# A change to a kernel

A Trainium2 kernel in raw Bass. Each change is traced through the code before it is run; then its result is given, and at the end why.

## The inputs

From the reference program:

~~~python
kernel_name = 'mk_seq_preln_d1_jaxref_r8_e99c20'
~~~

The reference program's inputs, by name, type and shape:

~~~text
L0_attn_hidden_size: float32 [2, 1024, 512]
L0_attn_Wq_c: float32 [192, 512]
L0_attn_bq_c: float32 [192]
L0_attn_Wq_up: float32 [6144, 192]
L0_attn_bq_up: float32 [6144]
L0_attn_Wkv_c: float32 [128, 512]
L0_attn_bkv_c: float32 [128]
L0_attn_Wkv_up: float32 [8192, 64]
L0_attn_bkv_up: float32 [8192]
L0_attn_Wo: float32 [512, 128]
L0_attn_bo: float32 [512]
L0_ffn_k0: bool [512, 512]
L0_ffn_s0: float32 []
L0_ffn_k1: bool [512, 512]
L0_ffn_s1: float32 []
L0_ffn_k2: bool [512, 512]
L0_ffn_s2: float32 []
~~~

## The kernel

This version passes the check below. Parts that the changes do not touch are left out, as marked.

~~~python
from contextlib import ExitStack
import numpy as np
import concourse.bass as bass
from concourse import mybir
F32 = mybir.dt.float32
F32R = mybir.dt.float32r
F16 = mybir.dt.float16
U8 = mybir.dt.uint8
I32 = mybir.dt.int32
ACT = mybir.ActivationFunctionType
ALU = mybir.AluOpType
AX = mybir.AxisListType
ds = bass.ds
P = 128
NH = 32
NOPE, ROPE, VH = 128, 64, 128
QHEAD = NOPE + ROPE
QL, KVL = 192, 64
QB = QL - P
HID = 512
KT = HID // P
BATCH, SEQ = 2, 1024
TOK = BATCH * SEQ
TT = TOK // P
BLK = 512
NB = TOK // BLK
UN = BLK // P
# ... lines 28 to 30 left out
SCALE = float(1.0 / np.sqrt(QHEAD))
# ... lines 32 to 38 left out
HG = 4
LIFT = float(12 * np.log(2.0))
NORM_MAX = 23.0
TINY = 1e-30
def f32(ap):
    return ap.bitcast(F32)
def prepare(nc, dram, keep):
    with ExitStack() as ctx:
        sb = lambda n, s, d=F32: ctx.enter_context(nc.sbuf_tensor(n, s, d))
        ps = lambda n: ctx.enter_context(nc.psum_tensor(n, [P, 512], F32))
        sem = lambda n: ctx.enter_context(nc.semaphore(n))
        raw = [sb(f"raw{i}", [P, HG, R_N]) for i in range(2)]
        full = sb("w_full", [P, HG, 2, P])
        split = [sb(f"w_split{i}", [P, HG, 3, P], F32R) for i in range(2)]
        wcA, wcB, bqk, bqr = (sb(n, [P, NH]) for n in ("wcA", "wcB", "bqk", "bqr"))
        wcAH, wcAL, wcBHL = (sb(n, [P, NH], F32R) for n in ("wcAH", "wcAL", "wcBHL"))
        scales = sb("scales", [P, HG, 2, ROPE])
        x_all = sb("x_all", [P, TT, HID])
        xn, xnH, xnL = keep["x0"], keep["w0"], sb("xnL", [P, KT, BLK], F32R)
# ... lines 58 to 66 stand in the diff
        kvf, qaf, qbf = sb("kvf", [P, BLK]), sb("qaf", [P, BLK]), sb("qbf", [P, BLK])
        psA, psB, psC = ps("psA"), ps("psB"), ps("psC")
        psT = [ps("psT0"), ps("psT1")]
        psN = ps("psN")
        psE, psF = ps("psE"), ps("psF")
        raw_in = [sem(f"raw_in{i}") for i in range(2)]
        split_out = [sem(f"split_out{i}") for i in range(2)]
        x_half = sem("x_half")
        bias_in, w_in, x_in, absorbed, emptied, rope_done, half_done, split_done, const = (
            sem(n) for n in ("bias_in", "w_in", "x_in", "absorbed", "emptied", "rope_done", "half_done", "split_done", "const"))
        stats, std_done, rstd_done, xn_ready, xn_used, xnH_ready, xnL_ready, wlH_ready, wlL_ready = (
            sem(n) for n in ("stats_p", "std_done", "rstd_done", "xn_ready", "xn_used", "xnH_ready", "xnL_ready",
# ... lines 79 to 90 stand in the diff
        block = ctx.enter_context(nc.Block())
        def turns(eng, head, turn):
            head(0)
            with eng.Fori(0, NB - 1) as n:
                turn(n, n + 1)
            turn(NB - 1, None)
        @block.gpsimd
        def _(pool):
            for free in (emptied, proj_out, latent_low, n_out, split_done, xn_used, xnL_ready, xnL_ready, *split_out):
                pool.sem_inc(free, 1)
            nc.gpsimd.memset(ident[:], 0.0).then_inc(const, 1)
# ... lines 102 to 108 stand in the diff
            nc.gpsimd.tensor_tensor(wlL[:], wl[:], f32(wlH[:]), ALU.subtract).then_inc(wlL_ready, 1)
            def scale_rope(n, i):
                pool.wait_ge(raw_in[i], 16 * n + 16)
                pool.wait_ge(split_done, 2 * n + i + 1)
                nc.gpsimd.tensor_tensor(full[:, :, :, KVL:P], raw[i][:, :, R_QR:R_N].rearrange("p h (s c) -> p h s c", s=2),
                                        scales[:], ALU.mult).then_inc(rope_done, 1)
            def low_latents(n, which):
                tok = ds(n * BLK, BLK)
# ... lines 117 to 123 stand in the diff
                low_latents(n, range(3))
                scale_rope(n, 1)
            scale_rope(NB - 1, 0)
            low_latents(NB - 1, (0,))
            scale_rope(NB - 1, 1)
            low_latents(NB - 1, (1, 2))
        @block.sync
        def _(sp):
            def load(g, i):
                sp.dma_start(raw[i][:], dram["raw"][g].rearrange("p (h c) -> p h c", h=HG)).then_inc(raw_in[i], 16)
            def load_x(n):
                sp.wait_ge(x_in, 16 * n)
                sp.dma_start(x_all[:, UN * n:UN * (n + 1), :],
                             dram["x"][n * BLK:(n + 1) * BLK, :].rearrange("(t p) d -> p t d", p=P)).then_inc(x_in, 16)
# ... lines 138 to 140 left out
            for half, loaded in enumerate((x_half, x_in)):
                sp.dma_start(x_all[:, 2 * half:2 * half + 2, :],
                             dram["x"][2 * half * P:2 * (half + 1) * P, :].rearrange("(t p) d -> p t d", p=P)).then_inc(loaded, 16)
            sp.dma_start(wl[:], dram["wlT"].rearrange("(k p) c -> p k c", p=P)).then_inc(w_in, 16)
            sp.dma_start(pb[:], dram["pb"]).then_inc(w_in, 16)
# ... lines 146 to 166 left out
        def _(pe):
            mm = nc.tensor.matmul
            def turned(n, tiles):
                for t in tiles:
                    pe.wait_ge(xnL_ready, UN * n + t + 1)
                    pe.wait_ge(xn_ready, UN * n + t + 1)
                    for k in range(KT):
                        last = nc.tensor.transpose(psT[t % 2][:, k * P:(k + 1) * P], xn[:, t, k * P:(k + 1) * P], ident[:])
                    last.then_inc(xn_used, 1)
            def project(n, which):
                if 0 in which:
                    pe.wait_ge(xnL_ready, UN * n + UN + 2)
                    pe.wait_ge(proj_out, 3 * n + 1)
                for j in which:
                    out, c = (psA, psB, psC)[j], slice(j * P, (j + 1) * P)
                    for k in range(KT):
                        mm(out[:], wlH[:, k, c], xnH[:, k, :], start=(k == 0), stop=False)
                        mm(out[:], wlH[:, k, c], xnL[:, k, :], start=False, stop=False)
                        last = mm(out[:], wlL[:, k, c], xnH[:, k, :], start=False, stop=(k == KT - 1))
                    last.then_inc(proj_done, 1)
            def absorb(n, i):
                pe.wait_ge(raw_in[i], 16 * n + 16)
                pe.wait_ge(emptied, 2 * n + i + 1)
                for h in range(HG):
                    right = raw[i][:, h, R_WK:R_WK + W]
                    mm(vA[:, h, :], raw[i][:, h, 0:P], right, start=True, stop=True)
# ... lines 193 to 213 stand in the diff
                    project(n, (2,))
                else:
                    project(n, range(3))
                    turned(nxt, (0, 1))
                    absorb(n, 0)
                pe.wait_ge(n_out, n + 1)
                pe.wait_ge(proj_out, 3 * n + 2)
# ... lines 221 to 227 left out
            mm(psA[0:NH, 0:1], bqk[:], ones[:], start=True, stop=True).then_inc(bsum_done, 1)
            banks = (psT[0], psT[1], psE, psF)
            for n in range(NB):
                tok, out = slice(n * BLK, (n + 1) * BLK), banks[n][0:NH, :]
                pe.wait_ge(latent_low, 3 * n + 4)
                mm(out, wcAH[:], keep["qaH"][:, tok], start=True, stop=False)
                mm(out, wcAH[:], keep["qaL"][:, tok], start=False, stop=False)
# ... lines 235 to 240 stand in the diff
                    last = nc.tensor.transpose(psA[:, t * NH:(t + 1) * NH], cT[:, t * P:(t + 1) * P], ident[0:NH, 0:NH])
            last.then_inc(c_done, 1)
        @block.scalar
        def _(act):
            def deviation(n):
                act.wait_ge(stats, 2 * UN * n + 2 * UN)
                nc.scalar.activation(std[:], mv[:, :, 1], ACT.Sqrt, bias=eps[:]).then_inc(std_done, 1)
# ... lines 248 to 252 left out
            def read_absorbed(n, i):
                g = 2 * n + i
                act.wait_ge(absorbed, g + 1)
                act.wait_ge(split_done, g + 1)
                heads = ds(g * HG, HG)
                nc.scalar.activation(full[:, :, 0, 0:KVL], vA[:, :, 0:KVL], ACT.Copy, scale=SCALE)
                nc.scalar.activation(full[0:QB, :, 1, 0:KVL], vB[0:QB, :, 0:KVL], ACT.Copy, scale=SCALE)
                nc.scalar.activation(wcA[:, heads], vA[:, :, KVL], ACT.Copy, scale=SCALE)
                nc.scalar.activation(wcB[0:QB, heads], vB[0:QB, :, KVL], ACT.Copy, scale=SCALE)
# ... lines 262 to 283 stand in the diff
                act.wait_ge(n_out, n + 1)
                act.wait_ge(latent_low, 3 * n + 1)
                if nxt is not None:
                    read_projected(n, range(3))
# ... lines 288 to 299 left out
            nc.scalar.activation(bsum[0:NH, :], psA[0:NH, 0:1], ACT.Copy).then_inc(bsum_out, 1)
            act.wait_ge(bsum_out, 1)
            for n, out in enumerate((psT[0], psT[1], psE, psF)):
                act.wait_ge(cT_done, n + 1)
                nc.scalar.activation(cT[:, n * BLK:(n + 1) * BLK], out[0:NH, :], ACT.Identity,
                                     bias=bsum[0:NH, :]).then_inc(cT_out, 1)
        @block.vector
        def _(dve):
            v = nc.vector
            def norm(n):
                rows = lambda t: x_all[:, ds(UN * n + t, 1), :].rearrange("p o d -> p (o d)")
# ... lines 311 to 321 left out
                v.reciprocal(rstd[:], std[:]).then_inc(rstd_done, 1)
                dve.wait_ge(rstd_done, n + 1)
                dve.wait_ge(xn_used, UN * n + 1)
                for t in range(UN):
                    v.tensor_scalar(xn[:, t, :], rows(t), mv[:, t, 0:1], rstd[:, t:t + 1],
                                    ALU.subtract, ALU.mult).then_inc(xn_ready, 1)
            def low_turned(n, tiles):
                for t in tiles:
                    dve.wait_ge(xnH_ready, UN * n + t + 1)
                    at = (slice(None), slice(None), slice(t * P, (t + 1) * P))
                    v.tensor_tensor(xnL[at], psT[t % 2][:].rearrange("p (k c) -> p k c", k=KT), f32(xnH[at]),
                                    ALU.subtract).then_inc(xnL_ready, 1)
            def split_absorbed(n, i):
                g = 2 * n + i
                heads = ds(g * HG, HG)
                dve.wait_ge(raw_in[i], 16 * n + 16)
                v.scalar_tensor_tensor(out=bqk[:, heads], in0=raw[i][:, :, R_BK], scalar=SCALE,
                                       in1=raw[i][:, :, R_BQ], op0=ALU.mult, op1=ALU.mult)
                dve.wait_ge(rope_done, g + 1)
# ... lines 341 to 346 stand in the diff
                v.tensor_tensor(low, full[:, :, 0, :], f32(high), ALU.subtract)
# ... lines 348 to 374 stand in the diff
                if nxt is not None:
                    low_turned(nxt, (0, 1))
                split_absorbed(n, 0)
                if nxt is not None:
# ... lines 379 to 384 stand in the diff
                    dve.wait_ge(wc_high, 2)
                    v.tensor_tensor(wcAL[:], wcA[:], f32(wcAH[:]), ALU.subtract)
                    v.tensor_tensor(wcBHL[QB:P, :], wcB[0:QB, :], f32(wcBHL[0:QB, :]), ALU.subtract).then_inc(wc_ready, 1)
                dve.wait_ge(n_done, n + 1)
                four = psN[:, 0:UN * KVL].rearrange("p (u c) -> p u c", u=UN)
                kvn = keep["kvn"][:, ds(UN * n, UN), :]
                v.tensor_copy(kvn[:, :, 0:KVL], four).then_inc(n_high, 1)
# ... lines 392 to 399 stand in the diff
            v.tensor_scalar(keep["c_lift"][:].rearrange("p (n h u) -> p n u h", n=NB, h=NH),
                            psA[:].rearrange("p (n u h) -> p n u h", n=NB, h=NH), LIFT, None, ALU.add)
def event(g, k):
    return 8 * g + k - 3
def attention(nc, dram, keep):
    with ExitStack() as ctx:
        sb = lambda n, s, d=F32: ctx.enter_context(nc.sbuf_tensor(n, s, d))
        sem = lambda n: ctx.enter_context(nc.semaphore(n))
        weff, weff_in = keep["weff"], keep["weff_in"]
# ... lines 409 to 416 stand in the diff
        wvs = sb("wv_scaled", [P, VH])
# ... lines 418 to 424 stand in the diff
        X = ctx.enter_context(nc.psum_tensor("X", [P, 2, BLK], F32))
        O = ctx.enter_context(nc.psum_tensor("O", [P, BLK], F32))
        V = ctx.enter_context(nc.psum_tensor("V", [P, BLK], F32))
        wv_in = [sem(f"wv_in{i}") for i in range(2)]
        row_in = [sem(f"row_in{i}") for i in range(2)]
# ... lines 430 to 440 stand in the diff
        def steps(eng, body, after=2):
            for b in range(NB):
                for h in (0, 1):
                    body(b * NH + h, b, h, h)
                with eng.Fori(1, NH // 2 - 1) as pair:
                    for par in range(2):
# ... lines 447 to 451 left out
        def exists(g):
            return not isinstance(g, int) or 0 <= g < NG
# ... lines 454 to 456 left out
        def _(sp):
            def load(g, weights, par):
                sp.wait_ge(q_filled, g - 1)
                sp.dma_start(f32(weff[par][:].rearrange("p t c -> p (t c)")), weights).then_inc(weff_in[par], 16)
            two_on = dram["weff_h"][2:NH]
            sp.dma_start(bv[:], dram["bv"]).then_inc(bv_in, 16)
            sp.dma_start(keep["x0"][:], dram["x"][0:BLK, :].rearrange("(t p) d -> p t d", p=P)).then_inc(ffn_in, 16)
# ... lines 464 to 468 left out
            def body(g, b, h, par):
                if exists(g + 2):
                    load(g + 2, two_on[h] if not isinstance(g, int) else dram["weff_h"][(h + 2) % NH], par)
                if exists(g - 1):
                    last = 1 - par
# ... lines 474 to 480 left out
        def _(pool):
            copied = sem("wv_copied")
            nc.gpsimd.memset(ones[:], 1.0).then_inc(ones_set, 1)
            nc.gpsimd.memset(unit[:], 1.0).then_inc(ones_set, 1)
            pool.wait_ge(ones_set, 2)
            nc.gpsimd.tensor_scalar(unit[:], unit[:], keep["inv"][:], None, ALU.mult).then_inc(ones_set, 1)
            pool.wait_ge(ones_set, 3)
            def ahead(b):
                row, row2 = keep["row"], keep["row2"]
                if b == 1:
# ... lines 491 to 493 left out
                    nc.gpsimd.affine_select(out=row[:], in_=row[:], compare_op=ALU.is_ge, fill=INH, base=EXC - 1,
                                            pattern=[[-P, KT]], channel_multiplier=-1).then_inc(row_ready, 1)
                    pool.wait_ge(row_ready, 2)
                    nc.gpsimd.tensor_scalar(row2[:, :, 0], row[:], 2.0, None, ALU.mult)
                    nc.gpsimd.tensor_scalar(row2[:, :, 1], row[:], -1.0, None, ALU.mult)
                if b == 2:
                    pool.wait_ge(ffn_in, 16 * 9)
                    nc.gpsimd.tensor_scalar(keep["w0"][:], keep["flags"][:, 0], 2.0, -1.0, ALU.mult, ALU.add)
                if b == 3:
# ... lines 503 to 508 stand in the diff
                    pool.wait_ge(onorm_low, g - 2)
                    ahead(b)
                if exists(g):
                    if not isinstance(g, int) or g >= 2:
                        pool.wait_ge(wv_split, g - 1)
                    pool.dma_start(wv[par][:], dram["wv"][h]).then_inc(wv_in[par], 16)
                if exists(g - 1):
# ... lines 516 to 519 left out
                    nc.gpsimd.tensor_tensor(wvH[i][:], wv[i][:], unit[:], ALU.mult).then_inc(copied, 1)
                    nc.gpsimd.tensor_tensor(wvs[:], wv[i][:], unit[:], ALU.mult).then_inc(copied, 1)
                    nc.gpsimd.tensor_tensor(wvHL[i][0:KVL, :], wv[i][0:KVL, :], unit[0:KVL, :], ALU.mult)
                    pool.wait_ge(copied, 2 * g)
                    nc.gpsimd.tensor_tensor(wvHL[i][KVL:P, :], wvs[KVL:P, :], f32(wvH[i][KVL:P, :]),
                                            ALU.subtract).then_inc(wv_split, 1)
                if exists(g - 2):
                    if not isinstance(g, int) or exists(g - 1):
                        pool.wait_ge(wv_split, g)
                    pool.wait_ge(row_in[par], 16 * turns(g - 2, par))
                    pool.wait_ge(o_out, g - 1)
# ... lines 531 to 534 left out
                    nc.gpsimd.tensor_tensor(turned(onormH[:]), turned(osum[:]), row, ALU.mult).then_inc(onorm_high, 1)
                    nc.gpsimd.tensor_tensor(turned(onorm[0:KVL, :]), turned(osum[0:KVL, :]), row[0:KVL],
                                            ALU.mult).then_inc(onorm_high, 1)
                    pool.wait_ge(onorm_high, 2 * g - 2)
                    nc.gpsimd.tensor_tensor(turned(onormLH[KVL:P, :]), turned(osum[0:KVL, :]), row[0:KVL],
                                            ALU.mult).then_inc(onorm_ready, 1)
# ... lines 541 to 546 stand in the diff
            mm = nc.tensor.matmul
            def project_queries(nxt, b, i):
                pe.wait_ge(weff_in[i], 16 * turns(nxt, i))
                tok = slice(b * BLK, (b + 1) * BLK)
                w = weff[i]
                mm(O[:], w[:, 0, :], keep["qaH"][:, tok], start=True, stop=False)
# ... lines 553 to 555 left out
                mm(O[:], w[:, 2, :], keep["qbL"][:, tok], start=False, stop=True).then_inc(q_filled, 1)
            def transposes(g, k, unit):
                if not isinstance(g, int) or event(g, k) > 2:
                    pe.wait_ge(low_out, event(g, k) - 2)
                for j in range(4):
                    tile = 4 * (k % 2) + j
                    last = nc.tensor.transpose(X[:, k % 2, j * P:(j + 1) * P], prob[unit][:, tile * P:(tile + 1) * P], ident[:])
                last.then_inc(x_filled, 1)
            project_queries(0, 0, 0)
            def body(g, b, h, par):
                on, one, two = exists(g), exists(g - 1), exists(g - 2)
                batch = ((g - 1) // NH if isinstance(g, int) else b) // 2
                def scores(u):
# ... lines 569 to 573 left out
                    for c in range(2):
# ... lines 575 to 578 left out
                        last = mm(out, qeL[par][:, q], keep["kvTH"][:, keys], start=False, stop=True)
# ... lines 580 to 583 left out
                def pv_low():
                    for kt in range(KEYT):
                        half = slice(kt % 2 * KVL, (kt % 2 + 1) * KVL)
# ... lines 587 to 589 left out
                def next_queries():
                    if not isinstance(g, int) or g >= 2:
                        pe.wait_ge(o_out, g - 1)
                    project_queries(g + 1, (g + 1) // NH if isinstance(g, int) else b, 1 - par)
                for u in range(UN):
# ... lines 595 to 602 left out
                    if u == 1 and isinstance(g, int) and g == NG:
                        pe.wait_ge(vsum_out, 1)
                        pe.wait_ge(ffn_in, 16 * 9)
                        for t in range(UN):
                            mm(projection[t], keep["vsum"][:, t * P:(t + 1) * P], keep["wo"][:],
# ... lines 608 to 614 stand in the diff
                        pv_high(4, 5)
                    if u == 2 and one:
                        pv_high(5, KEYT)
                    if u == 2 and two:
                        pe.wait_ge(wv_split, g - 1)
# ... lines 620 to 622 left out
                        mm(V[:], wvHL[par][:], onormLH[:], start=False, stop=isinstance(h, int) and h == 1).then_inc(wv_done, 1)
# ... lines 624 to 635 left out
        def _(act):
            def high(g, k, unit, p):
                act.wait_ge(x_filled, event(g, k))
                part = 4 * (k % 2)
                nc.scalar.activation(PTH[p][:, part:part + 4, unit * P:(unit + 1) * P],
# ... lines 641 to 647 stand in the diff
                def exp(head, u, i):
# ... lines 649 to 654 stand in the diff
                        if not isinstance(g, int) or g >= 3:
                            act.wait_ge(onorm_ready, g - 2)
                        act.wait_ge(pv_done, g - 1)
                        nc.scalar.activation(osum[:], O[:], ACT.Copy).then_inc(o_out, 1)
                    if u == 1 and on and exists(g + 1):
                        high_q(g + 1, h + 1 if not isinstance(g, int) else (h + 1) % NH, 1 - par)
# ... lines 661 to 667 left out
                if isinstance(g, int) and g == NG + 1:
                    act.wait_ge(row_ready, 1)
                    act.wait_ge(stats0, 2 * UN)
                    nc.scalar.activation(keep["std0"][:], keep["mv0"][:, :, 1], ACT.Sqrt,
                                         bias=keep["eps4"][:]).then_inc(std0_done, 1)
            steps(act, body)
        @block.vector
        def _(dve):
            v = nc.vector
            def low(g, k, unit, p):
                dve.wait_ge(high_out, event(g, k))
                part = 4 * (k % 2)
# ... lines 680 to 690 stand in the diff
                    col = par * UN + u
                    dve.wait_ge(scores_ready, 4 * g + u + 1)
                    v.reduce_max(mx[:, col:col + 1], S[:, u % 2, :], AX.X).then_inc(max_ready, 1)
                def negated(u):
                    col = par * UN + u
# ... lines 696 to 703 stand in the diff
                        if not isinstance(g, int) or g >= 3:
                            dve.wait_ge(recip_out, 16 * (g - 2))
# ... lines 706 to 713 stand in the diff
                            dve.wait_ge(projected0, t + 1)
                            v.tensor_tensor(keep["x0"][:, t, :], projection[t], keep["x0"][:, t, :], ALU.add).then_inc(summed0, 1)
                    if u == 2 and isinstance(g, int) and g == NG + 1:
                        dve.wait_ge(summed0, UN)
                        for t in range(UN):
                            v.bn_stats(keep["st0"][:, t, :], keep["x0"][:, t, :]).then_inc(stats0, 1)
                        dve.wait_ge(stats0, UN)
                        for t in range(UN):
                            v.bn_aggr(keep["mv0"][:, t, :], keep["st0"][:, t, :]).then_inc(stats0, 1)
                    if u == 3 and isinstance(h, int) and h == 1 and b:
                        dve.wait_ge(wv_done, b * NH)
                        v.tensor_copy(keep["vsum"][:, (b - 1) * BLK:b * BLK], V[:]).then_inc(vsum_out, 1)
# ... lines 726 to 731 left out
                if isinstance(g, int) and g == NG + 1:
                    dve.wait_ge(std0_done, 1)
                    v.reciprocal(keep["rstd0"][:], keep["std0"][:])
            steps(dve, body)
def feed_forward(nc, dram, keep):
    with ExitStack() as ctx:
        sb = lambda n, s, d=F32: ctx.enter_context(nc.sbuf_tensor(n, s, d))
        ps = lambda n: ctx.enter_context(nc.psum_tensor(n, [P, 512], F32))
        sem = lambda n: ctx.enter_context(nc.semaphore(n))
# ... lines 741 to 750 left out
        L = [ps(f"L{i}") for i in range(4)]
        C = [ps(f"C{i}") for i in range(4)]
# ... lines 753 to 758 left out
        ident = keep["ident"]
# ... lines 760 to 778 left out
        def _(pool):
# ... lines 780 to 783 left out
            for n in range(1, NB):
                if n < 3:
                    for k in range(KT):
                        last = nc.gpsimd.tensor_scalar(w[n][:, k, :], flags[:, n, k, :], row2[:, k, 0:1], row2[:, k, 1:2],
# ... lines 788 to 790 left out
                for t in range(UN * n, UN * (n + 1)):
                    last = nc.gpsimd.tensor_tensor(x1[:, t, :], x1[:, t, :], bo[:], ALU.add)
                last.then_inc(x_bo, 1)
        @block.tensor
        def _(pe):
            mm = nc.tensor.matmul
# ... lines 797 to 800 left out
            def turn(n):
                pe.wait_ge(normed, UN * n + UN)
                for k in range(KT):
                    for t in range(UN):
                        last = nc.tensor.transpose(C[k][:, t * P:(t + 1) * P], xn2[:, t, k * P:(k + 1) * P], ident[:])
                    last.then_inc(turned, 1)
            def hidden(layer, ready, base, free=None):
                for m in range(KT):
# ... lines 809 to 811 left out
                    for k in range(KT):
# ... lines 813 to 815 left out
                        last = mm(L[m][:], w[layer][:, k, cols], aL[layer][:, k, :], start=False, stop=(k == KT - 1))
                    last.then_inc(layers_done, 1)
            head = turn
            def tail(n, nxt):
# ... lines 820 to 827 left out
                for t in range(UN):
                    tok = slice(t * P, (t + 1) * P)
                    for k in range(KT):
# ... lines 831 to 833 left out
                        last = mm(L[t][:], aL[2][:, k, tok], w[2][:, k, :], start=False, stop=(k == KT - 1))
# ... lines 835 to 837 left out
        def _(act):
# ... lines 839 to 843 left out
            def high(n):
# ... lines 845 to 847 left out
            def relu(n, layer):
                for m in range(KT):
# ... lines 850 to 854 left out
                    nc.scalar.activation(aH[layer + 1][:, m, :], L[m][:], ACT.Relu,
                                         scale=sc2[:, layer:layer + 1]).then_inc(relu_done, 1)
# ... lines 857 to 872 left out
        def _(dve):
# ... lines 874 to 910 left out
            def tail(n, nxt):
# ... lines 912 to 918 left out
                for t in range(UN):
                    dve.wait_ge(layers_done, 3 * KT * n + 2 * KT + t + 1)
                    v.scalar_tensor_tensor(out=y[:, t, :], in0=L[t][:], scalar=sc[:, 2:3],
                                           in1=x1[:, ds(UN * n + t, 1), :].rearrange("p o d -> p (o d)"),
                                           op0=ALU.mult, op1=ALU.add).then_inc(y_done, 1)
            turns(dve, head, tail)
def layer(nc, dram):
    with ExitStack() as ctx:
        sb = lambda c, n, s, d=F32: c.enter_context(nc.sbuf_tensor(n, s, d))
        keep = {"ident": sb(ctx, "ident", [P, P]), "vsum": sb(ctx, "vsum", [P, TOK])}
# ... lines 929 to 935 left out
        }
        with ExitStack() as inner:
            keep |= {
                "weff": [sb(inner, f"weff{i}", [P, 3, P], F32R) for i in range(2)],
# ... lines 940 to 947 stand in the diff
            }
            prepare(nc, dram, keep)
            attention(nc, dram, keep)
        feed_forward(nc, dram, keep)
def laid_out(a):
# ... lines 953 to 958 left out
    raw = np.concatenate([wq[:, :NOPE], wkv[:, :NOPE], bkv[:, :NOPE, None], bq[:, :NOPE, None],
                          wq[:, NOPE:].transpose(0, 2, 1)[:, 0:P],
                          wq[:, NOPE:].transpose(0, 2, 1)[:, np.r_[P:QL, P:QL]]], axis=2)
    wvT = wkv[:, NOPE:].transpose(0, 2, 1)
    bqc = t("bq_c")
    out = {
        "x": t("hidden_size").reshape(TOK, HID),
# ... lines 966 to 972 stand in the diff
    for j in range(3):
        out[f"k{j}"] = np.asarray(a[f"L0_ffn_k{j}"])
        out[f"s{j}"] = np.asarray(a[f"L0_ffn_s{j}"]).reshape(1)
    return {n: np.ascontiguousarray(v) for n, v in out.items()}
# ... lines 977 to 990 left out
~~~

## The check

Each version is built for the chip and then run in the instruction-level simulator with its race detector on. The run must end, and the outputs must be finite and agree with the reference within bounds. A version can fail by a data race, a semaphore race, a deadlock, NaN or inf, wrong values, a read of memory that it has not written, or a refusal by the build. The simulator fills memory that was never written with NaN and refuses most reads of bytes that still belong to an earlier tile. The race detector takes semaphore waits and drains, with what follows from them, as order. Queue order serves between TensorE's matmuls and transposes, except in the row-tile case below; on another engine it does not order a compute instruction's write after an earlier compute instruction's read, whatever the distance. It also counts as data races, when nothing orders them, two engines on one PSUM bank and 32-partition quadrant, reads included; two matmuls from different row tiles of one tiling mode into one bank and quadrant; and two Pool instructions in which different Q7 cores both read or both write the same 16 partitions, the cores being counted from each operand's start partition. A wait on an engine's compute instruction covers its earlier compute instructions. Most reads of SBUF or PSUM bytes last written under another tensor's name are refused, padding included.

## Change 1, to the kernel above

~~~diff
--- before.py
+++ after.py
@@ -58,9 +58,12 @@
         cT = xn[0:NH].rearrange("p t d -> p (t d)")
         wl = sb("w_latent", [P, KT, 3 * P])
         wlH, wlL = sb("w_latentH", [P, KT, 3 * P], F32R), sb("w_latentL", [P, KT, 3 * P], F32R)
-        pb = sb("proj_bias", [P, 4])
-        wabs, bound, pbabs = sb("w_abs", [P, KT, P]), sb("kv_bound", [P, 1]), sb("kv_bias_abs", [P, 1])
-        power, scale, diag = sb("kv_power", [P, 1]), sb("kv_scale", [P, 1]), sb("kv_diag", [KVL, KVL])
+        pb, pbabs = sb("proj_bias", [P, 3]), sb("proj_bias_abs", [P, 3])
+        wabs, bound = sb("w_abs", [P, KT, 3 * P]), sb("latent_bound", [P, 3])
+        power, scale, kbias, kinv = (sb(n, [P, 1]) for n in ("kv_power", "kv_scale", "kv_bias", "kv_inverse"))
+        wmax, wtop, reach = sb("w_max", [P, NH // HG, 2]), sb("w_top", [P, 2]), sb("q_reach", [P, 2])
+        btop, term, top, qpower = (sb(n, [P, 1]) for n in ("beff_top", "term_bound", "term_top", "q_power"))
+        ones_all = sb("ones_all", [P, P])
         st, mv = sb("st", [P, UN, 6]), sb("mv", [P, UN, 2])
         std, rstd = sb("std", [P, UN]), sb("rstd", [P, UN])
         eps, ones, spare, bsum = (sb(n, [P, 1]) for n in ("eps", "ones", "spare_p", "bqk_sum"))
@@ -79,12 +82,16 @@
                              "wlH_ready", "wlL_ready"))
         proj_done, proj_out, latent_low, n_done, n_high, n_out = (
             sem(n) for n in ("proj_done", "proj_out", "latent_low", "n_done", "n_high", "n_out"))
-        wabs_ready, bound_done, bound_out, power_out, scale_out, diag_ready = (
-            sem(n) for n in ("wabs_ready", "bound_done", "bound_out", "power_out", "scale_out", "diag_ready"))
+        wabs_ready, bound_done, bound_out, power_out, scale_out, k_scaled = (
+            sem(n) for n in ("wabs_ready", "bound_done", "bound_out", "power_out", "scale_out", "k_scaled"))
+        qbound_done, q_step, reach_done, term_turned, top_spread = (
+            sem(n) for n in ("qbound_done", "q_step", "reach_done", "term_turned", "top_spread"))
         wc_high, wc_ready, bsum_done, bsum_out, cT_done, cT_out, c_done = (
             sem(n) for n in ("wc_high", "wc_ready", "bsum_done", "bsum_out", "cT_done", "cT_out", "c_done"))
         groups = NH // HG
         W = 66
+        B0 = UN * KVL
+        REACH, TERM, TOP = 3, 6, 7
         vA = psE[:, 0:HG * W].rearrange("p (h c) -> p h c", c=W)
         vB = psF[:, 0:HG * W].rearrange("p (h c) -> p h c", c=W)
         ident = keep["ident"]
@@ -102,7 +109,9 @@
             nc.gpsimd.memset(ones[:], 1.0).then_inc(const, 1)
             nc.gpsimd.memset(eps[:], EPS).then_inc(const, 1)
             nc.gpsimd.memset(scales[:], SCALE).then_inc(const, 1)
-            pool.wait_ge(const, 4)
+            nc.gpsimd.memset(ones_all[:], 1.0).then_inc(const, 1)
+            nc.gpsimd.memset(wmax[:], 0.0).then_inc(const, 1)
+            pool.wait_ge(const, 6)
             nc.gpsimd.affine_select(out=ident[:], in_=ident[:], compare_op=ALU.not_equal, fill=1.0, base=0,
                                     pattern=[[-1, P]], channel_multiplier=1).then_inc(const, 1)
             pool.wait_ge(wlH_ready, 1)
@@ -117,7 +126,8 @@
                 for j in which:
                     src, rows, part = ((kvf, P, "kvT"), (qaf, P, "qa"), (qbf, P, "qb"))[j]
                     pool.wait_ge(proj_out, 3 * n + j + 2)
-                    nc.gpsimd.tensor_tensor(keep[part + "L"][0:rows, tok], src[0:rows, :], f32(keep[part + "H"][0:rows, tok]),
+                    high = keep[part + "H"][0:rows, tok]
+                    nc.gpsimd.tensor_tensor(keep[part + "L"][0:rows, tok], src[0:rows, :], high if j == 0 else f32(high),
                                             ALU.subtract).then_inc(latent_low, 1)
             with pool.Fori(0, NB - 1) as n:
                 scale_rope(n, 0)
@@ -193,21 +203,26 @@
                     last = mm(vB[:, h, :], raw[i][:, h, P:R_BK], right, start=True, stop=True)
                 last.then_inc(absorbed, 1)
             def head(n):
-                pe.wait_ge(const, 5)
+                pe.wait_ge(const, 7)
                 turned(n, range(UN))
-                pe.wait_ge(wabs_ready, 2)
+                pe.wait_ge(wabs_ready, 1)
                 for k in range(KT):
-                    last = mm(psN[:, UN * KVL:UN * KVL + 1], wabs[:, k, :], ones[:], start=(k == 0), stop=(k == KT - 1))
+                    last = mm(psN[:, B0:B0 + 1], wabs[:, k, 0:P], ones[:], start=(k == 0), stop=(k == KT - 1))
                 last.then_inc(bound_done, 1)
                 pe.wait_ge(wlL_ready, 1)
             def turn_back(n):
-                pe.wait_ge(diag_ready, 1)
                 for u in range(UN):
-                    last = mm(psN[:, u * KVL:(u + 1) * KVL], kvf[0:KVL, u * P:(u + 1) * P], diag[:], start=True, stop=True)
+                    last = nc.tensor.transpose(psN[:, u * KVL:(u + 1) * KVL], kvf[0:KVL, u * P:(u + 1) * P], ident[0:KVL, 0:KVL])
                 last.then_inc(n_done, 1)
             def turn(n, nxt):
                 if nxt is None:
                     project(n, (0,))
+                    pe.wait_ge(wabs_ready, 3)
+                    for c in (1, 2):
+                        for k in range(KT):
+                            last = mm(psN[:, B0 + c:B0 + c + 1], wabs[:, k, c * P:(c + 1) * P], ones[:], start=(k == 0),
+                                      stop=(k == KT - 1))
+                    last.then_inc(qbound_done, 1)
                     absorb(n, 0)
                     project(n, (1,))
                     absorb(n, 1)
@@ -235,6 +250,14 @@
                 mm(out, wcAL[:], keep["qaH"][:, tok], start=False, stop=False)
                 mm(out, wcBHL[:], keep["qbH"][:, tok], start=False, stop=False)
                 mm(out, wcBHL[:], keep["qbL"][:, tok], start=False, stop=True).then_inc(cT_done, 1)
+                if n == 1:
+                    pe.wait_ge(q_step, REACH)
+                    mm(psN[:, B0 + 3:B0 + 4], ones_all[:], reach[:, 0:1], start=True, stop=True).then_inc(reach_done, 1)
+                if n == 2:
+                    pe.wait_ge(q_step, TERM)
+                    mm(psB[0:1, 0:P], term[:], ident[:], start=True, stop=True).then_inc(term_turned, 1)
+            pe.wait_ge(q_step, TOP)
+            mm(psN[:, B0 + 4:B0 + 5], ones_all[0:1, :], top[0:1, :], start=True, stop=True).then_inc(top_spread, 1)
             for n in range(NB):
                 pe.wait_ge(cT_out, n + 1)
                 for t in range(UN * n, UN * (n + 1)):
@@ -262,22 +285,24 @@
                 nc.scalar.activation(keep["beff"][0:KVL, heads], vB[QB:P, :, KVL + 1], ACT.Copy,
                                      scale=SCALE).then_inc(emptied, 1)
             def head(n):
-                act.wait_ge(const, 4)
+                act.wait_ge(const, 6)
                 deviation(n)
                 act.wait_ge(w_in, 32)
                 nc.scalar.activation(wlH[:], wl[:], ACT.Copy).then_inc(wlH_ready, 1)
-                for half in range(2):
-                    nc.scalar.activation(wabs[:, :, half * KVL:(half + 1) * KVL], wl[:, :, 0:KVL],
-                                         ACT.Abs).then_inc(wabs_ready, 1)
-                nc.scalar.activation(pbabs[:], pb[:, 3:4], ACT.Abs).then_inc(wabs_ready, 1)
+                nc.scalar.activation(wabs[:, :, 0:P], wl[:, :, 0:P], ACT.Abs).then_inc(wabs_ready, 1)
+                nc.scalar.activation(pbabs[:], pb[:], ACT.Abs).then_inc(wabs_ready, 1)
                 read_turned(n, range(UN))
+                nc.scalar.activation(wabs[:, :, P:3 * P], wl[:, :, P:3 * P], ACT.Abs).then_inc(wabs_ready, 1)
             def read_projected(n, which):
                 tok = ds(n * BLK, BLK)
                 for j in which:
                     out, src, hi = ((kvf, psA, "kvTH"), (qaf, psB, "qaH"), (qbf, psC, "qbH"))[j]
                     act.wait_ge(proj_done, 3 * n + j + 1)
-                    nc.scalar.activation(out[:], src[:], ACT.Identity, bias=pb[:, j:j + 1])
-                    nc.scalar.activation(keep[hi][:, tok], src[:], ACT.Identity, bias=pb[:, j:j + 1]).then_inc(proj_out, 1)
+                    if j == 0:
+                        act.wait_ge(k_scaled, 1)
+                    factor, bias = (scale[:, 0:1], kbias[:, 0:1]) if j == 0 else (1.0, pb[:, j:j + 1])
+                    nc.scalar.activation(out[:], src[:], ACT.Identity, bias=bias, scale=factor)
+                    nc.scalar.activation(keep[hi][:, tok], src[:], ACT.Identity, bias=bias, scale=factor).then_inc(proj_out, 1)
             def turn(n, nxt):
                 if nxt is not None:
                     deviation(nxt)
@@ -341,6 +366,8 @@
                 dve.wait_ge(emptied, g + 2)
                 dve.wait_ge(split_out[i], 16 * n + 1)
                 high, low = split[i][:, :, 0, :], split[i][:, :, 1, :]
+                v.reduce_max(wmax[:, ds(g, 1), 0], full[:, :, 0, :], AX.XY, apply_absolute_value=True)
+                v.reduce_max(wmax[0:QB, ds(g, 1), 1], full[0:QB, :, 1, :], AX.XY, apply_absolute_value=True)
                 v.tensor_copy(high, full[:, :, 0, :]).then_inc(half_done, 1)
                 v.tensor_copy(split[i][0:QB, :, 2, :], full[0:QB, :, 1, :]).then_inc(half_done, 1)
                 dve.wait_ge(half_done, 2 * g + 1)
@@ -348,27 +375,64 @@
                 dve.wait_ge(half_done, 2 * g + 2)
                 v.tensor_tensor(split[i][QB:P, :, 2, :], full[0:QB, :, 1, :], f32(split[i][0:QB, :, 2, :]),
                                 ALU.subtract).then_inc(split_done, 1)
-            def scales_of_values():
+            def scales_of_latents():
                 dve.wait_ge(bound_done, 1)
-                dve.wait_ge(wabs_ready, 3)
-                v.scalar_tensor_tensor(out=bound[:], in0=psN[:, UN * KVL:UN * KVL + 1], scalar=NORM_MAX, in1=pbabs[:],
+                dve.wait_ge(wabs_ready, 2)
+                v.scalar_tensor_tensor(out=bound[:, 0:1], in0=psN[:, B0:B0 + 1], scalar=NORM_MAX, in1=pbabs[:, 0:1],
                                        op0=ALU.mult, op1=ALU.add).then_inc(bound_out, 1)
                 dve.wait_ge(bound_out, 1)
-                v.tensor_scalar(bound[:], bound[:], TINY, None, ALU.max).then_inc(bound_out, 1)
+                v.tensor_scalar(bound[:, 0:1], bound[:, 0:1], TINY, None, ALU.max).then_inc(bound_out, 1)
                 dve.wait_ge(bound_out, 2)
-                v.tensor_scalar(power[:].bitcast(I32), bound[:].bitcast(I32), 0x7F800000, None,
+                v.tensor_scalar(power[:].bitcast(I32), bound[:, 0:1].bitcast(I32), 0x7F800000, None,
                                 ALU.bitwise_and).then_inc(power_out, 1)
                 dve.wait_ge(power_out, 1)
                 v.reciprocal(scale[:], power[:]).then_inc(scale_out, 1)
-                v.tensor_scalar(keep["inv"][:], power[:], 2.0 ** -14, None, ALU.mult)
+                v.tensor_scalar(kinv[:], power[:], 2.0 ** -14, None, ALU.mult)
+                v.tensor_scalar(keep["inv"][0:KVL, :], power[0:KVL, :], 2.0 ** -14, None, ALU.mult)
+                v.tensor_scalar(keep["inv"][KVL:P, :], power[0:KVL, :], 2.0 ** -14, None, ALU.mult)
                 dve.wait_ge(scale_out, 1)
                 v.tensor_scalar(scale[:], scale[:], 2.0 ** 14, None, ALU.mult).then_inc(scale_out, 1)
                 dve.wait_ge(scale_out, 2)
-                v.tensor_scalar(diag[:], ident[0:KVL, 0:KVL], scale[0:KVL, 0:1], None, ALU.mult).then_inc(diag_ready, 1)
+                v.tensor_scalar(kbias[:], pb[:, 0:1], scale[:, 0:1], None, ALU.mult).then_inc(k_scaled, 1)
+            def reach_of_queries():
+                dve.wait_ge(qbound_done, 1)
+                v.scalar_tensor_tensor(out=bound[:, 1:3], in0=psN[:, B0 + 1:B0 + 3], scalar=NORM_MAX, in1=pbabs[:, 1:3],
+                                       op0=ALU.mult, op1=ALU.add).then_inc(q_step, 1)
+                dve.wait_ge(split_done, groups + 1)
+                v.reduce_max(wtop[:], wmax[:].rearrange("p g s -> p s g"), AX.X).then_inc(q_step, 1)
+                dve.wait_ge(q_step, 2)
+                v.tensor_tensor(reach[:, 1:2], wtop[:, 1:2], bound[:, 2:3], ALU.mult).then_inc(scale_out, 1)
+                dve.wait_ge(scale_out, 3)
+                v.scalar_tensor_tensor(out=reach[:, 0:1], in0=wtop[:, 0:1], scalar=bound[:, 1:2], in1=reach[:, 1:2],
+                                       op0=ALU.mult, op1=ALU.add).then_inc(q_step, 1)
+            def scale_of_queries():
+                dve.wait_ge(bias_in, 16)
+                v.tensor_scalar(keep["beff"][KVL:P, :], bqr[KVL:P, :], SCALE, None, ALU.mult).then_inc(q_step, 1)
+                dve.wait_ge(q_step, 4)
+                v.reduce_max(btop[:], keep["beff"][:], AX.X, apply_absolute_value=True).then_inc(q_step, 1)
+                dve.wait_ge(q_step, 5)
+                dve.wait_ge(reach_done, 1)
+                v.scalar_tensor_tensor(out=term[:], in0=psN[:, B0 + 3:B0 + 4], scalar=btop[:, 0:1], in1=kinv[:],
+                                       op0=ALU.add, op1=ALU.mult).then_inc(q_step, 1)
+                dve.wait_ge(term_turned, 1)
+                v.reduce_max(top[0:1, :], psB[0:1, 0:P], AX.X).then_inc(q_step, 1)
+                dve.wait_ge(top_spread, 1)
+                v.tensor_scalar(qpower[:], psN[:, B0 + 4:B0 + 5], TINY, None, ALU.max).then_inc(q_step, 1)
+                dve.wait_ge(q_step, 8)
+                v.tensor_scalar(qpower[:].bitcast(I32), qpower[:].bitcast(I32), 0x7F800000, None,
+                                ALU.bitwise_and).then_inc(q_step, 1)
+                dve.wait_ge(q_step, 9)
+                v.tensor_scalar(keep["unscale"][:], qpower[:], 2.0 ** -14, None, ALU.mult).then_inc(q_step, 1)
+                dve.wait_ge(q_step, 10)
+                v.reciprocal(qpower[:], keep["unscale"][:]).then_inc(q_step, 1)
+                dve.wait_ge(q_step, 11)
+                v.tensor_tensor(keep["qscale"][:], qpower[:], kinv[:], ALU.mult).then_inc(q_step, 1)
+                dve.wait_ge(q_step, 12)
+                v.tensor_scalar(keep["beff"][:], keep["beff"][:], keep["qscale"][:, 0:1], None, ALU.mult)
             def head(n):
                 norm(n)
                 low_turned(n, range(UN))
-                scales_of_values()
+                scales_of_latents()
             def turn(n, nxt):
                 if nxt is not None:
                     norm(nxt)
@@ -379,6 +443,7 @@
                     low_turned(nxt, (2, 3))
                 split_absorbed(n, 1)
                 if nxt is None:
+                    reach_of_queries()
                     dve.wait_ge(emptied, groups + 1)
                     v.tensor_copy(wcAH[:], wcA[:]).then_inc(wc_high, 1)
                     v.tensor_copy(wcBHL[0:QB, :], wcB[0:QB, :]).then_inc(wc_high, 1)
@@ -392,8 +457,7 @@
                 dve.wait_ge(n_high, n + 1)
                 v.tensor_tensor(kvn[:, :, KVL:P], four, kvn[:, :, 0:KVL], ALU.subtract).then_inc(n_out, 1)
             turns(dve, head, turn)
-            dve.wait_ge(bias_in, 16)
-            v.tensor_scalar(keep["beff"][KVL:P, :], bqr[KVL:P, :], SCALE, None, ALU.mult)
+            scale_of_queries()
             dve.wait_ge(c_done, 1)
             v.tensor_copy(keep["c_all"][:].rearrange("p (n h u) -> p n u h", n=NB, h=NH),
                           psA[:].rearrange("p (n u h) -> p n u h", n=NB, h=NH))
@@ -409,8 +473,9 @@
         wv = [sb(f"wv{i}", [P, VH]) for i in range(2)]
         wvH = [sb(f"wvH{i}", [P, VH], F32R) for i in range(2)]
         wvHL = [sb(f"wvHL{i}", [P, VH], F32R) for i in range(2)]
-        qeH = [sb(f"qeH{i}", [P, BLK], F32R) for i in range(2)]
-        qeL = [sb(f"qeL{i}", [P, BLK], F32R) for i in range(2)]
+        qef = [sb(f"qef{i}", [P, BLK]) for i in range(2)]
+        qeH = [sb(f"qeH{i}", [P, BLK], F16) for i in range(2)]
+        qeL = [sb(f"qeL{i}", [P, BLK], F16) for i in range(2)]
         prob = [sb(f"prob{i}", [P, SEQ]) for i in range(UN)]
         PTH = [sb(f"PTH{i}", [P, KEYT, BLK], F16) for i in range(2)]
         PTL = [sb(f"PTL{i}", [P, KEYT, BLK], F16) for i in range(2)]
@@ -418,7 +483,7 @@
         onorm, onormH, onormLH = sb("onorm", [P, BLK]), sb("onormH", [P, BLK], F32R), sb("onormLH", [P, BLK], F32R)
         osum = sb("osum", [P, BLK])
         recip_row = [sb(f"recip_row{i}", [P, BLK]) for i in range(2)]
-        mx, shift, rs, recip = (sb(n, [P, 2 * UN]) for n in ("mx", "shift", "rs", "recip"))
+        mx, top, shift, rs, recip = (sb(n, [P, 2 * UN]) for n in ("mx", "top", "shift", "rs", "recip"))
         bv, ones = sb("bv", [NH, VH]), sb("ones_row", [NH, BLK])
         unit = sb("unit_tile", [P, VH])
         S = ctx.enter_context(nc.psum_tensor("S", [P, 2, SEQ], F32))
@@ -430,11 +495,11 @@
         names = ("bv_in", "ones_set", "scores_ready", "max_ready", "shift_ready", "probs_ready", "x_filled",
                  "high_out", "low_out", "recip_ready", "recip_out", "pv_done", "onorm_ready", "wv_done", "vsum_out",
                  "wv_split", "onorm_high", "onorm_low", "ffn_in", "row_ready", "bo_added", "projected0", "summed0",
-                 "stats0", "std0_done", "q_filled", "q_high", "q_low", "o_out")
+                 "stats0", "std0_done", "q_filled", "q_high", "q_low", "o_out", "top_ready")
         (bv_in, ones_set, scores_ready, max_ready, shift_ready, probs_ready, x_filled, high_out, low_out,
          recip_ready, recip_out, pv_done, onorm_ready, wv_done, vsum_out,
          wv_split, onorm_high, onorm_low, ffn_in, row_ready, bo_added, projected0, summed0,
-         stats0, std0_done, q_filled, q_high, q_low, o_out) = (sem(n) for n in names)
+         stats0, std0_done, q_filled, q_high, q_low, o_out, top_ready) = (sem(n) for n in names)
         ident = keep["ident"]
         projection = [S[:, t // 2, (t % 2) * BLK:(t % 2 + 1) * BLK] for t in range(UN)]
         block = ctx.enter_context(nc.Block())
@@ -503,6 +568,10 @@
                     for t in range(UN):
                         last = nc.gpsimd.tensor_tensor(keep["x0"][:, t, :], keep["x0"][:, t, :], keep["bo"][:], ALU.add)
                     last.then_inc(bo_added, 1)
+            def low_q(nxt, i):
+                pool.wait_ge(q_high, nxt + 1)
+                nc.gpsimd.tensor_tensor(qeL[i][:], qef[i][:], qeH[i][:], ALU.subtract).then_inc(q_low, 1)
+            low_q(0, 0)
             def body(g, b, h, par):
                 if isinstance(h, int) and h == 1 and 0 < b < NB:
                     pool.wait_ge(wv_split, g - 1)
@@ -541,6 +610,8 @@
                     pool.wait_ge(onorm_ready, g - 1)
                     nc.gpsimd.tensor_tensor(onormLH[0:KVL, :], onorm[0:KVL, :], f32(onormH[0:KVL, :]),
                                             ALU.subtract).then_inc(onorm_low, 1)
+                if exists(g) and exists(g + 1):
+                    low_q(g + 1, 1 - par)
             steps(pool, body)
         @block.tensor
         def _(pe):
@@ -608,7 +679,7 @@
                                start=True, stop=True).then_inc(projected0, 1)
                     if u == 1 and one:
                         if exists(g + 1) and on:
-                            pe.wait_ge(q_low, g + 2)
+                            pe.wait_ge(q_high, g + 2)
                         pe.wait_ge(high_out, event(g, 2))
                         pv_high(0, 4)
                         pe.wait_ge(high_out, event(g, 3))
@@ -641,7 +712,9 @@
                                      X[:, k % 2, :].rearrange("p (k c) -> p k c", k=4), ACT.Copy).then_inc(high_out, 1)
             def high_q(nxt, h, i):
                 act.wait_ge(q_filled, nxt + 1)
-                nc.scalar.activation(qeH[i][:], O[:], ACT.Identity, bias=keep["beff"][:, ds(h, 1)]).then_inc(q_high, 1)
+                bias, factor = keep["beff"][:, ds(h, 1)], keep["qscale"][:, 0:1]
+                nc.scalar.activation(qef[i][:], O[:], ACT.Identity, bias=bias, scale=factor)
+                nc.scalar.activation(qeH[i][:], O[:], ACT.Identity, bias=bias, scale=factor).then_inc(q_high, 1)
             high_q(0, 0, 0)
             def body(g, b, h, par):
                 on, one, two = exists(g), exists(g - 1), exists(g - 2)
@@ -649,6 +722,7 @@
                     col = i * UN + u
                     act.wait_ge(shift_ready, 4 * head + u + 1)
                     nc.scalar.activation(prob[u][:], S[:, u % 2, :], ACT.Exp, bias=shift[:, col:col + 1],
+                                         scale=keep["unscale"][:, 0:1],
                                          accum_out=rs[:, col:col + 1]).then_inc(probs_ready, 1)
                 for u in range(UN):
                     if u == 0 and two:
@@ -680,11 +754,6 @@
                 at = (slice(None), slice(part, part + 4), slice(unit * P, (unit + 1) * P))
                 v.tensor_tensor(PTL[p][at], X[:, k % 2, :].rearrange("p (k c) -> p k c", k=4), PTH[p][at],
                                 ALU.subtract).then_inc(low_out, 1)
-            def low_q(nxt, h, i):
-                dve.wait_ge(q_high, nxt + 1)
-                v.scalar_tensor_tensor(out=qeL[i][:], in0=O[:], scalar=keep["beff"][:, ds(h, 1)],
-                                       in1=f32(qeH[i][:]), op0=ALU.add, op1=ALU.subtract).then_inc(q_low, 1)
-            low_q(0, 0, 0)
             def body(g, b, h, par):
                 on, one, two = exists(g), exists(g - 1), exists(g - 2)
                 def maximum(u):
@@ -696,8 +765,10 @@
                     at = ds((b * NH + h) * UN + u, 1)
                     bias, lifted = keep["c_all"][:, at], keep["c_lift"][:, at]
                     dve.wait_ge(max_ready, 4 * g + u + 1)
-                    v.scalar_tensor_tensor(out=shift[:, col:col + 1], in0=mx[:, col:col + 1], scalar=bias, in1=lifted,
-                                           op0=ALU.add, op1=ALU.subtract, reverse1=True).then_inc(shift_ready, 1)
+                    v.scalar_tensor_tensor(out=top[:, col:col + 1], in0=mx[:, col:col + 1], scalar=keep["unscale"][:, 0:1],
+                                           in1=bias, op0=ALU.mult, op1=ALU.add).then_inc(top_ready, 1)
+                    dve.wait_ge(top_ready, 4 * g + u + 1)
+                    v.tensor_tensor(shift[:, col:col + 1], lifted, top[:, col:col + 1], ALU.subtract).then_inc(shift_ready, 1)
                 for u in range(UN):
                     if u == 1 and one:
                         dve.wait_ge(probs_ready, 4 * g)
@@ -706,8 +777,6 @@
                             dve.wait_ge(onorm_ready, g - 2)
                         v.reciprocal(recip[:, (1 - par) * UN:(2 - par) * UN],
                                      rs[:, (1 - par) * UN:(2 - par) * UN]).then_inc(recip_ready, 1)
-                    if u == 1 and on and exists(g + 1):
-                        low_q(g + 1, h + 1 if not isinstance(g, int) else (h + 1) % NH, 1 - par)
                     if u == 2 and isinstance(g, int) and g == NG:
                         dve.wait_ge(bo_added, 1)
                         for t in range(UN):
@@ -940,8 +1009,8 @@
                 "weff_in": [inner.enter_context(nc.semaphore(f"weff_in{i}")) for i in range(2)],
                 "beff": sb(inner, "beff", [P, NH]), "c_all": sb(inner, "c_all", [P, NG * UN]),
                 "c_lift": sb(inner, "c_lift", [P, NG * UN]),
-                "inv": sb(inner, "kv_inv", [P, 1]),
-                "kvTH": sb(inner, "kvTH", [P, TOK], F32R), "kvTL": sb(inner, "kvTL", [P, TOK], F32R),
+                "inv": sb(inner, "kv_inv", [P, 1]), "qscale": sb(inner, "q_scale", [P, 1]), "unscale": sb(inner, "unscale", [P, 1]),
+                "kvTH": sb(inner, "kvTH", [P, TOK], F16), "kvTL": sb(inner, "kvTL", [P, TOK], F16),
                 "kvn": sb(inner, "kvn", [P, TT, P], F16),
                 "qaH": sb(inner, "qaH", [P, TOK], F32R), "qaL": sb(inner, "qaL", [P, TOK], F32R),
                 "qbH": sb(inner, "qbH", [P, TOK], F32R), "qbL": sb(inner, "qbL", [P, TOK], F32R),
@@ -966,7 +1035,7 @@
         "raw": raw.reshape(NH // HG, HG, P, R_N).transpose(0, 2, 1, 3).reshape(NH // HG, P, HG * R_N),
         "bqrT": bq[:, NOPE:].T,
         "wlT": np.concatenate([t("Wkv_c").T, t("Wq_c").T[:, twice]], axis=1),
-        "pb": np.stack([t("bkv_c"), bqc[:P], bqc[np.r_[P:QL, P:QL]], t("bkv_c")[np.r_[0:KVL, 0:KVL]]], axis=1),
+        "pb": np.stack([t("bkv_c"), bqc[:P], bqc[np.r_[P:QL, P:QL]]], axis=1),
         "wv": np.concatenate([wvT, wvT], axis=1), "bv": bkv[:, NOPE:],
         "woT": t("Wo").T, "bo": t("bo"),
     }
~~~

### Trace

1. The hunks, in order.
- Buffers: `pb` and `pbabs` become [P,3] and `wabs` [P,KT,3P]. New are `kbias`, `kinv`, `wmax`, `wtop`, `reach`, `btop`, `term`, `top`, `qpower`, `ones_all`; `diag` goes.
- Semaphores: `diag_ready` goes. `k_scaled`, `qbound_done`, `q_step`, `reach_done`, `term_turned`, `top_spread` come; B0 = 256.
- Pool: two more memsets and `const` 6. `low_latents` reads `kvTH` as F16.
- PE `head` waits for `const` 7 and `wabs_ready` 1. `turn_back` becomes a transpose without `diag_ready`. The last turn gains matmuls into `psN[:, 257:259]`.
- PE tail: matmuls into `psN[:,259]`, `psB[0:1,0:128]`, `psN[:,260]`.
- ACT `head`: three `wabs_ready` increments. `read_projected` scales j = 0 after `k_scaled`.
- DVE: two `reduce_max` into `wmax`; `scales_of_latents`, `reach_of_queries`, `scale_of_queries`.
- Attention: `qef`, F16 `qeH`/`qeL`, `top`, `top_ready`. `low_q` moves to Pool, the PE wait becomes `q_high`, and `exp` takes a scale.
- `keep`: F16 `kvTH`/`kvTL`, `qscale`, `unscale`. The host `pb` has three columns.

2. Space and operands. Per partition, `wabs` grows by 4096 B and `ones_all` by 512 B, while `kvTH` and `kvTL` shrink by 8192 B together. In attention `qef` adds 4096 B and the F16 `qeH`/`qeL` give back 4096 B. No PSUM tensor is added. The new Pool `low_q` has three SBUF operands. Each new DVE instruction takes at most one PSUM tensor input, and the paired pointer scalars are all fp32. The matmul into `psB[0:1, 0:P]` contracts 128 partitions on both operands; the one into column 260 contracts one on both. No printed operand calls for a refusal.

3. `const`. Pool makes six increments, waits for 6, and `affine_select` gives 7, which PE awaits. Is `wmax` zeroed before DVE writes it? `split_absorbed` waits for `emptied >= g + 2`, raised by ACT after `act.wait_ge(const, 6)`. Partitions 64 to 127 of `wmax[:, :, 1]` are therefore written zeros when `wtop` reads them.

4. Head, bank `psN`. PE writes column 256 after `wabs_ready` 1, which covers `wabs[:, :, 0:P]`. DVE reads it after `bound_done` 1 and `wabs_ready` 2 (`pbabs`). With `diag_ready` gone, is `turn_back(0)` still behind that read? PE waits `proj_out >= 2`. That increment follows `act.wait_ge(k_scaled, 1)`, and `k_scaled` is the last instruction of `scales_of_latents`. The chain closes it.

5. The counters up to the last turn.
- `n_out` starts at 1. DVE raises it at the end of each turn, after two reads of `four = psN[:, 0:256]`: 2, 3, 4 after turns 0, 1, 2.
- `xnL_ready` starts at 2 and gains one per tile. It reaches 18 with `low_turned(3, (2, 3))`, which stands in DVE turn 2 before `split_absorbed(2, 1)` and before `dve.wait_ge(n_done, 3)`.
- `proj_out` starts at 1 and reaches 10 with ACT's `read_projected(2, range(3))`, which follows `act.wait_ge(n_out, 3)`. That value belongs to DVE turn 1.

6. PE turn 3. The order is `project(3, (0,))`, then `pe.wait_ge(wabs_ready, 3)`, then eight matmuls into `psN[:, 257:258]` and `psN[:, 258:259]` on all 128 partitions. Are these behind DVE's turn-2 reads of `four`?
- The waits in front of them are `xnL_ready >= 18`, `proj_out >= 10` and `wabs_ready >= 3`.
- By step 5 the first covers DVE only up to the middle of turn 2, and the second, which also follows ACT's `deviation(3)`, only up to the `bn_aggr` calls of `norm(3)` early in turn 2. The third comes from ACT's `head`.
- The wait that covers those reads, `pe.wait_ge(n_out, n + 1)` with value 4, stands after the `if`/`else`, later in PE's stream than the new matmuls.

7. Could an `absorb` of turn 2 carry the order? `absorb(2, 1)` waits `emptied >= 6`, raised by `read_absorbed(2, 0)` after `split_done >= 5`, which is `split_absorbed(1, 1)` in DVE turn 1. It gives nothing for turn 2's reads of `four`. The rest of PE's turn (lines 221 to 227) is left out. In the other direction, DVE's reads wait only for `n_done >= 3`, which `turn_back(2)` raises before the new matmuls are issued, so they are not behind the matmuls either.

8. Do columns 257 to 258 and 0 to 255 conflict? `psN` is [P, 512] fp32, 2 KiB per partition, one bank. The Trainium skill, "PSUM — Partial Sum Buffer", states that two engines on one bank and quadrant collide even at different addresses. The check counts such a pair as a data race. The TensorE write and the VectorE reads cover the same four quadrants, and no printed wait orders them in either direction. This is a PSUM bank race on `psN` at the start of turn 3.

9. `reach_of_queries` reads `psN[:, 257:259]` after `qbound_done` 1, which orders it behind its producer. Is it ordered against `turn_back(3)`, which writes columns 0 to 255? PE's printed waits right before it are `n_out >= 4` and `proj_out >= 11`, and neither follows this read; nor do those of its two absorbs. DVE's `n_done >= 4` wait comes after the read. On the printed lines this is a second unordered pair on the bank.

10. PE tail, n = 1. The matmul into column 259 waits for `q_step >= 3`. The increments are bound 1, `wtop` 2, `reach` 3. DVE's turn-3 reads of `four` come after that third increment, and `latent_low >= 7` is Pool's. A third possible conflict on `psN` arises here; the waits on lines 221 to 227 are left out.

11. The remaining `q_step` chain: `beff` 4, `btop` 5, `term` 6 = TERM, `top` 7 = TOP, then 8 to 12, each awaited by the next DVE instruction. All increments come from DVE, so each value has one source. PE needs 3, 6 and 7, and DVE supplies them after `qbound_done`, `reach_done` and `term_turned`, each raised earlier in PE's order. No cycle forms. Column 260 is written after 7, which covers the read of column 259. `scale_out` runs 1, 2 in `head` and 3 in `reach_of_queries`.

12. Attention. ACT alone now reads `O` for the queries, and `q_high` sits on its second activation, so `pe.wait_ge(q_high, g + 2)` frees the bank for `pv_high`. Pool reads `qef[i]` and `qeH[i]` after `q_high >= nxt + 1`, which covers both writes. Whether ACT's rewrite two heads later follows Pool's read depends on the waits in `scores`, which are left out. `top` is written and then read behind `top_ready >= 4g + u + 1`, one increment per `negated`. All of this runs after `prepare`.

13. Weighing. No refusal, unwritten read or deadlock shows in the printed lines before turn 3 of `prepare`. The first fault is that of steps 6 to 8: new matmuls into `psN`, placed ahead of the `n_out >= 4` wait, against DVE's turn-2 reads of the same bank. It is unordered on every schedule as far as the printed lines go. Steps 9 and 10 add further conflicts on that bank later, so one unseen wait is unlikely to close them all. The forecast is a data race on the PSUM bank `psN`.

Verdict before the run: it fails with a data race (chance of passing: 5 in 100).

### Result

The version failed with a data race.

~~~text
PsumBankConflict: PSUM bank conflict (core 0): DVE READ(psN) and the earlier PE WRITE(psN) both use PSUM bank 5, partitions 0-31, and nothing orders them: the earlier instruction is PE instruction #256 and engine DVE is only synchronized with PE instructions through #236.
Prior Instruction I-391 :  PE Matmult out=[dt.float32@psN_set+258:[[512, 128], [1, 1]]] in=[dt.float32@ones_set:[[1, 128], [1, 1]], dt.float32@w_abs_set+1408:[[1536, 128], [1, 128]]] start_tensor_calc=False stop_tensor_calc=True tile_size=(128, 128) tile_position=(0, 0)  update:S[qbound_done]++1
Current Instruction I-861 : DVE TensorCopy out=[dt.float16@kvn_set:R[DVE_tmp_868][[2048, 128], [128, 4], [1, 64]]] in=[dt.float32@psN_set:[[512, 128], [1, 256]]]  update:S[n_high]++1
~~~

## Trying a fix

Steps 6 to 8 found this fault. PE #256 (I-391) is the last turn-3 matmul into `psN` column 258, and I-861 is DVE's `kvn` copy of columns 0 to 255; DVE is synchronized with PE only through #236. The matmuls need `n_out >= 4` first. The unordered pairs of steps 9 and 10 need waits too, and `psB`, unordered in the printed lines, gets one.

~~~diff
--- before.py
+++ after.py
@@ -219,4 +219,5 @@
                     project(n, (0,))
                     pe.wait_ge(wabs_ready, 3)
+                    pe.wait_ge(n_out, n + 1)
                     for c in (1, 2):
                         for k in range(KT):
@@ -228,4 +229,5 @@
                     absorb(n, 1)
                     project(n, (2,))
+                    pe.wait_ge(q_step, 1)
                 else:
                     project(n, range(3))
@@ -253,7 +255,9 @@
                 if n == 1:
                     pe.wait_ge(q_step, REACH)
+                    pe.wait_ge(n_out, NB + 1)
                     mm(psN[:, B0 + 3:B0 + 4], ones_all[:], reach[:, 0:1], start=True, stop=True).then_inc(reach_done, 1)
                 if n == 2:
                     pe.wait_ge(q_step, TERM)
+                    pe.wait_ge(proj_out, 3 * NB + 1)
                     mm(psB[0:1, 0:P], term[:], ident[:], start=True, stop=True).then_inc(term_turned, 1)
             pe.wait_ge(q_step, TOP)
~~~

`n_out` 4 and 5 put DVE's `psN` reads of turns 2 and 3 before the new matmuls; `q_step` 1 puts the bound read before `turn_back(3)`. Both absorbs and all projections of turn 3 are issued before that wait, so no cycle shows. `proj_out` ends at 13, `n_out` at 5. Left-out lines of ACT and PE, and faults hidden in attention or in the fp16 values, remain the risk. A pass is likely. Chance of passing: 77 in 100.

The patched version failed with a data race.

~~~text
RaceCondition: Serialization hazard (Pool instruction with Q7 core 0 reading SBUF partitions 64-79 then Pool instruction with Q7 core 4 reading SBUF partitions 64-79): the earlier instruction is Pool instruction #44 and engine Pool is only synchronized with Pool instructions through #42 when the current instruction issues; two Q7 cores both reading, or both writing, the same 16 SBUF partitions at the same time can corrupt data and hang the Pool engine (seen on trn2 hardware). Make the Pool engine wait for the earlier instruction's completion before it issues the current one.
Earlier instruction:
I-1267 :  PL TensorTensor wait:S[wv_copied]>=2 out=[dt.float32r@wvHL0_set+8192:[[128, 64], [1, 128]]] in=[dt.float32@wv_scaled_set+8192:[[128, 64], [1, 128]], dt.float32@wvH0_set+8192:[[128, 64], [1, 128]]] op=AluOpType.subtract  update:S[wv_split]++1
Current instruction:
[cut]
~~~

### A second try, on top of the first

The first try's cause held: the `psN` conflict is gone, and a race it hid in `attention` shows. I-1267, Pool #44, is body 1's subtract reading `wvs[KVL:P, :]` and `wvH`; its operands start at partition 64, so Q7 core 0 reads 64-79. Body 1 skips the `exists(g - 2)` branch and with it `pool.wait_ge(wv_split, g)`. Next in the printed lines is the change's `low_q(2, 0)`, whose operands start at partition 0, so core 4 reads 64-79. It waits only for `q_high`; Pool is synchronized through #42. The current instruction is cut and is likely this one. The moved `low_q` needs `wv_split >= g` from g = 1 on. Later bodies have that wait in the branch, and their `onormLH[KVL:P, :]` write is covered by `onorm_ready`.

~~~diff
--- before.py
+++ after.py
@@ -616,4 +616,6 @@
                                             ALU.subtract).then_inc(onorm_low, 1)
                 if exists(g) and exists(g + 1):
+                    if not isinstance(g, int) or g >= 1:
+                        pool.wait_ge(wv_split, g)
                     low_q(g + 1, 1 - par)
             steps(pool, body)
~~~

Body g makes the g-th `wv_split` increment before the new wait, so it cannot block and orders the partition-64 read before `low_q`. In the next body the `copied` wait covers `low_q` before the next such read. No count or space changes. The remaining risk is what this fault hid: ACT's reuse of `qef` against Pool through the left-out `scores` waits, hidden Pool lines, and the fp16 accuracy. Chance of passing: 80 in 100.

The patched version passed the check.

The run confirms that the second race is gone, and no fault remains in the simulator; the patched version was not run on a chip. The message cuts off the later instruction of the second race; that it is `low_q(2, 0)` is read from the printed order, and the pass with a wait just before it agrees. The second try laid all of ACT's reuse of `qef` on left-out `scores` waits; from g = 3 on a printed wait orders it, as the hindsight shows. The patch cures both faults and keeps the change. It gives up overlap: the bound matmuls and `absorb(3, 0)` wait for DVE's turn 2. From body 2 on the `wv_split` wait repeats one already made, and `proj_out` 13 exceeds the 12 that comes with ACT's last `psB` read. No run tested the `q_step` 1, `n_out` 5 or `proj_out` 13 wait alone.

## Why change 1 failed

Before the change the TensorE stream printed no in-turn write to `psN` ahead of its `n_out` wait, which kept each trip's writes behind the previous trip's reads. By the Trainium skill, "PSUM — Partial Sum Buffer", disjoint columns of one bank and quadrant still collide.

The second fault has its own rule. Pool's Q7 cores are counted from the operand's start partition, so when neighbouring instructions that start at 64 and at 0 both read, or both write, the same 16 partitions, two different cores do it. The Trainium skill, "GPSIMD Engine Reference", states that one Pool instruction does not hold back the next. Before the change `low_q` ran on DVE, so it never followed the `wvHL` subtract on Pool.

By that PSUM page a chip is harmed when the two accesses to the bank and quadrant overlap in time: a collision error, and mostly wrong data in the reads (not run).

The trace in hindsight. The forecast was right. Steps 6 to 8 decided it; 18, 10 and 4 recount correctly. Step 2's byte counts and operand checks hold. Steps 7, 9, 10 and 12 rested on left-out lines; the first message settles step 7: no unseen wait orders the pair. The patched version orders step 9's pair (`q_step` 1) and step 10's (`n_out` 5); neither was shown failing. The trace did not check the `psB[0:1, 0:P]` matmul against ACT's `psB` reads. Step 12 followed the semaphores of the moved `low_q` but not the start partitions of its Pool neighbours, where the second run failed. Its sentence that ACT's rewrite depends on the left-out `scores` waits holds only for the rewrites at g = 1 and 2: from g = 3 on the printed `act.wait_ge(onorm_ready, g - 2)` stands before `high_q` for head g + 1, and Pool raises that count in body g - 1, after the `low_q` for head g - 1 in body g - 2.

To carry over. When new matmuls use spare columns of a PSUM bank that another engine reads every loop trip, check that a wait, direct or through other engines, orders them against each of those reads, in one direction or the other; here the wait for the previous trip's reads had to stand before them in the TensorE stream. Distinct columns in one bank and quadrant give no protection. When work moves to Pool, compare its start partitions with those of its neighbours, in the first bodies too, where a guarded branch may skip the wait.
